# A change to a kernel

A Trainium2 kernel in raw Bass. Each change is traced through the code before it is run; then its result is given, and at the end why.

## The inputs

From the reference program:

~~~python
kernel_name = 'mk_gnn_resnorm_d2_gnn_r32_e14e48'
~~~

The reference program's inputs, by name, type and shape:

~~~text
x: float32 [3125, 64]
src: int32 [100000]
dst: int32 [100000]
edge_attr_3: float32 [100000, 3]
edge_weight1: float32 [100000, 1]
L0_gnn_Wi: float32 [128, 64]
L0_gnn_bi: float32 [128]
L0_gnn_Wq: float32 [4, 128, 128]
L0_gnn_bq: float32 [4, 128]
L0_gnn_Wk: float32 [4, 128, 128]
L0_gnn_bk: float32 [4, 128]
L0_gnn_Wv: float32 [4, 128, 128]
L0_gnn_bv: float32 [4, 128]
L0_gnn_Ws: float32 [4, 128, 128]
L0_gnn_bs: float32 [4, 128]
L0_gnn_Wbeta: float32 [4, 1, 384]
L0_gnn_ln_g: float32 [4, 128]
L0_gnn_ln_b: float32 [4, 128]
L0_gnn_W1: float32 [4, 512, 128]
L0_gnn_b1: float32 [4, 512]
L0_gnn_W2: float32 [4, 128, 512]
L0_gnn_b2: float32 [4, 128]
L0_gnn_Wo: float32 [64, 128]
L0_gnn_bo: float32 [64]
L1_gnn_mw1: float32 [144, 128]
L1_gnn_mb1: float32 [128]
L1_gnn_mw2: float32 [128, 64]
L1_gnn_mb2: float32 [64]
L1_gnn_uw1: float32 [128, 64]
L1_gnn_ub1: float32 [64]
L1_gnn_uw2: float32 [64, 64]
L1_gnn_ub2: float32 [64]
L1_gnn_ln_g: float32 [64]
L1_gnn_ln_b: float32 [64]
~~~

## The kernel

This version passes the check below. Parts that the changes do not touch are left out, as marked.

~~~python
from contextlib import ExitStack
import numpy as np
import concourse.bass as bass
from concourse import mybir
F32 = mybir.dt.float32
BF16 = mybir.dt.bfloat16
I32 = mybir.dt.int32
ALU = mybir.AluOpType
ACT = mybir.ActivationFunctionType
X = mybir.AxisListType.X
P = 128
N = 3125
E = 100000
L = 4
HEADS, DH = 8, 16
HID = HEADS * DH
# ... lines 17 to 29 stand in the diff
KVW = HID + HEADS * VW
BW = 5
# ... lines 32 to 35 left out
HALF = GW // 2
BIG = 1.0e30
START = (RING - 1) * NG + 1
NBASIS = 16
STACK = P // NBASIS
QS, BAND = 2 * HID, KVW
# ... lines 42 to 48 stand in the diff
            return ctx.enter_context(nc.sbuf_tensor(name, shape, dt))
        def sem(name):
            return ctx.enter_context(nc.semaphore(name))
        def sems(name, n):
            return [sem(f"{name}{k}") for k in range(n)]
        bank = [ctx.enter_context(nc.psum_tensor(f"bank{k}", [P, 512], F32)) for k in range(8)]
        kv_table = nc.dram_tensor("kv_table", [NPAD, KVW], F32, kind="Internal").ap()
        src_table = nc.dram_tensor("src_table", [NPAD, HID], F32, kind="Internal").ap()
        flat_dst = nc.dram_tensor("flat_dst", [VC * P * P + P], F32, kind="Internal").ap()
        flat_rst = nc.dram_tensor("flat_rst", [VC * P * P + P], BF16, kind="Internal").ap()
        flat_len = nc.dram_tensor("flat_len", [VC * P * P], F32, kind="Internal").ap()
# ... lines 60 to 69 stand in the diff
        terms = sb("terms", [3 * NG, RING, G * P], BF16)
        ones = sb("ones", [P, P])
# ... lines 72 to 74 left out
        qs = sb("qs", [P, NB, QS])
        acc = sb("acc", [P, NB, HEADS * VW])
        flat_acc = acc[:, :, :].rearrange("p b k -> p (b k)")
# ... lines 78 to 84 stand in the diff
        rst_sum = sb("rst_sum", [P, CHUNKS, 2])
        cont = sb("cont", [1, CHUNKS])
# ... lines 87 to 92 left out
        vec0 = sb("vec0", [P, VEC0_W])
# ... lines 94 to 100 stand in the diff
        u_1 = sb("u_1", [P, 64])
        u_2 = sb("u_2", [64, 64])
        slots = sb("slots", [P, RING, CH, KVW])
        flat_slots = slots[:, :, :, :].rearrange("p a c k -> p (a c k)")
        idx = sb("idx", [P, RING, CH], I32)
        oh = sb("oh", [P, 2, CH, P])
        ohT = sb("ohT", [P, 2, G, P])
# ... lines 108 to 130 left out
        def rows_of(n, width=P):
# ... lines 132 to 150 left out
        row = flat_slots[:, 9000:9000 + 12 * (NB + 1)].rearrange("p (a b) -> p a b", a=12)
        rowi = flat_slots[:, 9400:9400 + 4 * (NB + 1)].bitcast(I32).rearrange("p (a b) -> p a b", a=4)
        vt = flat_slots[:, 9600:9600 + 4 * VC].rearrange("p (a b) -> p a b", a=4)
# ... lines 154 to 158 left out
        rst_r = flat_slots[:, 0:CHUNKS * P // 2].bitcast(BF16).rearrange("p (c e) -> p c e", c=CHUNKS)
        oh_f = oh[:, :, :, :].rearrange("p a c k -> p (a c k)")
        r_dst = oh_f[:, 0:VC * P].rearrange("p (c e) -> p c e", c=VC)
# ... lines 162 to 168 stand in the diff
        r_terms = flat_slots[:, 13000:13000 + 3 * VC * P // 2].bitcast(BF16).rearrange("p (f c e) -> p f c e", f=3, c=VC)
        r_near = flat_slots[:, 2000:2000 + VC * P].rearrange("p (c e) -> p c e", c=VC)
# ... lines 171 to 173 left out
        ld_const, ld_w1, ld_layer, ld_dst = sem("ld_const"), sem("ld_w1"), sem("ld_layer"), sem("ld_dst")
        su_step, su_count, su_idx, su_rows = sem("su_step"), sem("su_count"), sem("su_idx"), sem("su_rows")
        su_flat, su_prev, su_rst, su_tabs = sem("su_flat"), sem("su_prev"), sem("su_rst"), sem("su_tabs")
# ... lines 177 to 179 left out
        in_ps, in_act, s_ps, q_ev, h_ev = sem("in_ps"), sem("in_act"), sem("s_ps"), sem("q_ev"), sem("h_ev")
        ld_q, ld_kv, f2_ps, weighed = sem("ld_q"), sem("ld_kv"), sem("f2_ps"), sem("weighed")
        wo_ps, wo_ev, x_new = sem("wo_ps"), sem("wo_ev"), sem("x_new")
        sums_ready, deviations_ready, x_sums, x_devs = sem("sums_ready"), sem("deviations_ready"), sem("x_sums"), sem("x_devs")
        x_dev = sb("x_dev", [P, BW])
        x_ps, x_out, src_ps, dst_ps, pair_q, pair_s = sem("x_ps"), sem("x_out"), sem("src_ps"), sem("dst_ps"), sem("pair_q"), sem("pair_s")
        r_ps = sem("r_ps")
        t_in, t_ps, t_out = sem("t_in"), sem("t_ps"), sem("t_out")
        m_ps, m_ev, ffn_ps, ffn_act = sem("m_ps"), sem("m_ev"), sem("ffn_ps"), sem("ffn_act")
        h_new, a_ps, a_ev, tab_out, post = sem("h_new"), sem("a_ps"), sem("a_ev"), sem("tab_out"), sem("post")
        act_req, act_ans = sem("act_req"), sem("act_ans")
        node_done, acc_zero = sem("node_done"), sem("acc_zero")
        idx_in = sems("idx_in", RING)
        kv_in = [sems(f"kv_in{k}_", NG) for k in range(RING)]
        slot_free = [sems(f"slot_free{k}_", NG) for k in range(RING)]
        oh_made, sq_spread, ohT_made, q_spread = sem("oh_made"), sem("sq_spread"), sem("ohT_made"), sem("q_spread")
        spread_used, alpha_done, alpha_turned = sem("spread_used"), sem("alpha_done"), sem("alpha_turned")
        rcol_done, fwd_one, bwd_one = sem("rcol_done"), sem("fwd_one"), sem("bwd_one")
        rows_turned, rows_copied, carry_set = sem("rows_turned"), sem("rows_copied"), sem("carry_set")
        carries_packed = sem("carries_packed")
        f_done, b_done, cols_turned, cols_copied = sem("f_done"), sem("b_done"), sem("cols_turned"), sem("cols_copied")
# ... lines 201 to 212 stand in the diff
                   max_done, node_done, ohT_made, oh_made, sq_spread, one_set, out_free,
                   out_ready, post, q_spread, rbf_done, rcol_done, rows_copied, rows_turned,
                   scale_done, shift_done, shift_spread, silu_done, spread_used, sq_done, t_in,
# ... lines 216 to 235 stand in the diff
                sp.dma_start(dst, a[name]).then_inc(ld_const, 16)
# ... lines 237 to 244 left out
            sp.dma_start(flat_dst[0:1].rearrange("(a b) -> a b", a=1), edge_word[:, 0:1]).then_inc(su_dstd, 16)
# ... lines 246 to 252 stand in the diff
            sp.wait_ge(su_rst, 1)
# ... lines 254 to 260 left out
            def stage_indices(k, l, i):
                c = RING * i + k
                sp.wait_ge(spread_used, START + NG * (l * CHUNKS + c - RING + 1))
                sp.dma_start(idx[:, k, :], src_e[:, bass.ds(c * CH, CH)]).then_inc(idx_in[k], 16)
                sp.dma_start(terms[:, k, :], flat_rel[:, bass.ds(c * CH * P, CH * P)].rearrange("f (j x) -> f j x", j=NG))\
                    .then_inc(terms_in[k], 16)
# ... lines 267 to 272 left out
            def load_layer(l):
                sp.wait_ge(h_new, START + 2 * NI * l)
                sp.dma_start(vec0[:, :], a["vec0"][bass.ds(l, 1), :].to_broadcast([P, VEC0_W])).then_inc(ld_layer, 16)
                sp.dma_start(cols[:, :], a["cols"][bass.ds(l * P, P), :]).then_inc(ld_layer, 16)
                sp.dma_start(w_1[:, :], a["w_1"][bass.ds(l * P, P), :]).then_inc(ld_layer, 16)
                sp.dma_start(w_2[:, :, :].rearrange("p a b -> p (a b)"), a["w_2"][bass.ds(l * P, P), :]).then_inc(ld_layer, 16)
            def store_table(l):
                for i in range(NI):
                    sp.wait_ge(a_ev, START + NB * l + BW * (i + 1))
# ... lines 282 to 290 stand in the diff
            sp.wait_ge(su_termsd, 48)
# ... lines 292 to 304 left out
            for i in range(NI):
                sp.wait_ge(pair_s, START + 2 * (i + 1))
# ... lines 307 to 315 stand in the diff
                             dx[:, :, 0:64]).then_inc(out_sent, 16)
# ... lines 317 to 325 left out
        def _(pool):
# ... lines 327 to 329 left out
            for c in range(VC):
                for dst, name in ((rows_i, "src_t"), (rows_d, "dst_t"), (rows_l, "len_t")):
                    pool.indirect_dma_start(dst[:, c, :], None, a[name],
                                            bass.IndirectOffsetOnAxis(ap=vti[:, 0, c:c + 1], axis=0)).then_inc(su_rows, 16)
            uses = [[pool.alloc_register(f"uses{k}_{j}") for j in range(NG)] for k in range(RING)]
# ... lines 335 to 358 stand in the diff
                act.wait_ge(t_ps, START + n + 1)
                act.copy(aT5[:, 0:4 * P], bank[0][:, :]).then_inc(t_out, 1)
                act.copy(aT5[:, 4 * P:GW], bank[1][:, 0:P]).then_inc(t_out, 1)
            def turned_onehots(g, j):
                act.wait_ge(sq_spread, START + NG * g + j + 1)
# ... lines 364 to 366 left out
            def attend_step(l, i, k, ahead):
                g = l * CHUNKS + RING * i + k
                act.wait_ge(rows_turned, START + g + 1)
                act.wait_ge(f_done, START + g)
                act.wait_ge(gap_done, START + g)
                act.copy(f_in[:, :, :, 1:CH + 1], bank[5][0:1, 0:2 * P].rearrange("p (a h t) -> p a h t", a=2, t=CH))\
                    .then_inc(rows_copied, 1)
                act.wait_ge(b_done, START + g)
                act.copy(b_in[:, :, :, 0:CH], bank[5][0:1, 2 * P:4 * P].rearrange("p (a h t) -> p a h t", a=2, t=CH))\
                    .then_inc(rows_copied, 1)
                if ahead:
                    turned_onehots(g + 1, 0)
                act.wait_ge(cols_turned, START + g + 1)
                act.wait_ge(bwd_two, START + g)
                act.copy(icol[:, :], bank[5][:, 0:2]).then_inc(cols_copied, 1)
                if ahead:
                    turned_onehots(g + 1, 1)
                act.wait_ge(shift_spread, START + g + 1)
                act.wait_ge(acc_scaled, START + g)
                act.activation(scale[:, :], bank[5][:, 8:16], ACT.Exp, scale=0.25).then_inc(scale_done, 1)
                act.wait_ge(arg_done, START + g + 1)
                act.wait_ge(ex_turned, START + g)
                act.activation(ex[:, :], bwd[:, :], ACT.Exp, scale=0.25).then_inc(ex_done, 1)
                if ahead:
                    turned_onehots(g + 1, 2)
                    turned_onehots(g + 1, 3)
# ... lines 393 to 403 left out
            def message_step(i, k, ahead):
                c = RING * i + k
                g = L * CHUNKS + c
                if ahead:
                    load_lengths(c + 1, k + 1)
                    distances(RING // 2 * i + (k + 1) // 2 + 1, c + 1, k + 1)
                for j in range(NG):
                    silu(g, k, j)
                    if j + 2 < NG:
                        turned_onehots(g, j + 2)
                if ahead:
                    turned_onehots(g + 1, 0)
                    turned_onehots(g + 1, 1)
                    basis(c + 1, k + 1)
# ... lines 418 to 462 left out
            def sources(i):
                act.wait_ge(src_ps, START + i + 1)
                act.copy(kvst[:, i * BW:i * BW + 4, 0:HID], bank[0][:, :].rearrange("p (b k) -> p b k", b=4)).then_inc(pair_s, 1)
                act.copy(kvst[:, i * BW + 4, 0:HID], bank[1][:, 0:HID]).then_inc(pair_s, 1)
            def layer(l, last):
# ... lines 468 to 478 stand in the diff
                deviations(l, 0)
# ... lines 480 to 504 left out
            distances(1, 0, 0)
# ... lines 506 to 516 stand in the diff
                act.wait_ge(act_req, START + NI * L + 3 * i + 1)
# ... lines 518 to 524 left out
        def _(pe):
            def turn_blocks(n):
                pe.wait_ge(t_in, START + n + 1)
                pe.wait_ge(t_out, START + 2 * n)
                for b in range(BW):
                    mm = pe.transpose(bank[b // 4][:, (b % 4) * P:(b % 4 + 1) * P], tsrc[:, b, :], ident[:, :])
                mm.then_inc(t_ps, 1)
            def times(n, m, weights, width):
                pe.wait_ge(t_out, START + 2 * n + 2)
                pe.wait_ge(m_ev, START + m)
                for b in range(BW):
                    mm = pe.matmul(bank[2 + b // 4][:, (b % 4) * P:(b % 4) * P + width], aT5[0:weights.shape[0], b * P:(b + 1) * P], weights,
                                   start=True, stop=True)
                mm.then_inc(m_ps, 1)
            def spread_terms(g, turn, k, j):
                pe.wait_ge(terms_in[k], 16 * (turn + 1))
                pe.wait_ge(ohT_made, START + NG * g + max(j - 1, 0))
                pe.matmul(bank[j % 2][:, :], spread[:, j, :], terms[:, k, :], start=True, stop=True).then_inc(sq_spread, 1)
            def rows(g, k, j, blocks, basis=None):
                pe.wait_ge(ohT_made, START + NG * g + j + 1)
# ... lines 545 to 551 stand in the diff
                        mm = pe.matmul(o, rbf[:, k % 2, half, :], m_1c[:, q, :],
                                       start=False, stop=True)
                mm.then_inc(q_spread, 1)
# ... lines 555 to 566 stand in the diff
                pe.wait_ge(alpha_done, START + NG * g + NG)
                pe.wait_ge(w_done, START + NG * g)
                pe.transpose(bank[4][:, 0:P], alpha[:, :, :].rearrange("p h t -> p (h t)"), ident[:, :])\
                    .then_inc(alpha_turned, 1)
# ... lines 571 to 577 stand in the diff
                for m, col in enumerate((fwd[:, P - 1:P], rcol[:, 0:1], bwd[:, 0:1], rcol[:, 1:2])):
                    mm = pe.transpose(bank[5][0:1, m * P:(m + 1) * P], col, ident[:, :])
                mm.then_inc(rows_turned, 1)
                if ahead:
                    blocks = block_numbers(c + 1)
                    spread_terms(n, turn_n, kn, 0)
                pe.wait_ge(carries_packed, START + 2 * g + 2)
                pe.wait_ge(rows_copied, START + 2 * g + 2)
                pe.matmul(bank[5][:, 0:1], c_row[:, 0, :], ones[0:1, 0:1], start=True, stop=True)
                pe.matmul(bank[5][:, 1:2], c_row[:, 1, :], ones[0:1, 0:1], start=True, stop=True)\
                    .then_inc(cols_turned, 1)
                if ahead:
                    spread_terms(n, turn_n, kn, 1)
                    rows(n, kn, 0, blocks)
                pe.wait_ge(shift_done, START + g + 1)
                pe.wait_ge(cols_copied, START + g + 1)
                pe.wait_ge(oh_made, START + 2 * g + 1)
                pe.matmul(bank[5][:, 8:16], oh[:, k % 2, 0, :], shift[:, :], start=True, stop=True)\
                    .then_inc(shift_spread, 1)
                if ahead:
                    spread_terms(n, turn_n, kn, 2)
                pe.wait_ge(ex_done, START + g + 1)
                pe.transpose(bank[4][:, P:2 * P], ex[:, :], ident[:, :]).then_inc(ex_turned, 1)
                if ahead:
                    rows(n, kn, 1, blocks)
                    spread_terms(n, turn_n, kn, 3)
                    rows(n, kn, 2, blocks)
                add_up(g, k, 0, HEADS * VW, w_done, g)
                add_up(g, k, 1, HEADS * VW, w_done, g)
                if ahead:
                    rows(n, kn, 3, blocks)
                add_up(g, k, 2, HEADS * VW, w_done, g)
                add_up(g, k, 3, HEADS * VW, w_done, g)
                if ahead:
                    turn_alpha(n)
            def front(g, turn, k, blocks, basis=None):
                spread_terms(g, turn, k, 0)
                spread_terms(g, turn, k, 1)
                for j in range(NG):
                    rows(g, k, j, blocks, basis)
                    if j + 2 < NG:
                        spread_terms(g, turn, k, j + 2)
# ... lines 620 to 626 stand in the diff
                    spread_terms(n, turn_n, kn, 1)
                add_up(g, k, 0, HID + 1, silu_done, c)
                add_up(g, k, 1, HID + 1, silu_done, c)
                if ahead:
                    pe.wait_ge(rbf_done, START + c + 2)
                    rows(n, kn, 0, blocks, c)
                    spread_terms(n, turn_n, kn, 2)
                    rows(n, kn, 1, blocks, c)
                    spread_terms(n, turn_n, kn, 3)
                for j in (2, 3):
                    add_up(g, k, j, HID + 1, silu_done, c)
                    if ahead:
                        rows(n, kn, j, blocks, c)
# ... lines 640 to 715 left out
            def pairs(i):
                pe.wait_ge(x_out, START + 2 * i + 2)
                for b in range(BW):
                    mm = pe.matmul(bank[b // 4][:, b % 4 * P:(b % 4 + 1) * P], xT5[i % 2][:, b, :], m_1[:, 0:HID],
# ... lines 720 to 723 left out
                for b in range(BW):
                    mm = pe.matmul(bank[7 if b < 4 else 4][:, b % 4 * P:(b % 4 + 1) * P], xT5[i % 2][:, b, :],
# ... lines 726 to 737 left out
            def layer(l, last):
# ... lines 739 to 751 stand in the diff
                contract(l, 0, lambda: turn_rows(l, 1, last))
# ... lines 753 to 769 left out
            pe.wait_ge(su_prev, 32)
            with pe.Fori(0, LAST) as l:
                layer(l, False)
            layer(LAST, True)
# ... lines 774 to 785 stand in the diff
                    times(LN_B + 3 * i + k, 3 * i + k, weights[:, :], 64)
        @block.vector
        def _(dve):
# ... lines 789 to 815 left out
            step(dve.tensor_scalar(row[:, 3, :], rp, float(P - 1), None, ALU.add))
            step(dve.tensor_copy(rowi[:, 0, :], row[:, 3, :]))
# ... lines 818 to 839 stand in the diff
            dve.tensor_copy(vti[:, 0, :], vt[:, 2, :]).then_inc(su_idx, 1)
            step(dve.tensor_scalar(vt[:, 1, :], vt[:, 0, :], float(P), None, ALU.mult))
# ... lines 842 to 853 left out
            for k in range(2 * VC):
                c = k % VC
                dve.wait_ge(su_turned, k + 1)
                dst = src_e if k < VC else rel_e
# ... lines 858 to 869 left out
            dve.tensor_copy(vt[:, 3, 3:4], vt[:, 2, 3:4]).then_inc(su_rst, 1)
            dve.wait_ge(su_tabs, 16 * 2 * HEADS)
            step(dve.tensor_reduce(rst_sum[:, :, 0], rst[:, :, :], axis=X, op=ALU.add))
# ... lines 873 to 879 stand in the diff
                step(dve.tensor_scalar(st[2][:, :], st[2][:, :], 1.0 / width, None, ALU.mult))
                step(dve.tensor_tensor(y, y, bcl(st[2][:, :], width), ALU.subtract))
                step(dve.tensor_tensor(z, y, y, ALU.mult))
                dve.tensor_reduce(st[5][:, :], z, axis=X, op=ALU.add).then_inc(act_req, 1)
                dve.wait_ge(act_ans, START + request)
                step(dve.reciprocal(st[6][:, :], st[4][:, :]))
                step(dve.tensor_tensor(y, y, bcl(st[6][:, :], width), ALU.mult))
            def onehots(g, k, c, half):
# ... lines 888 to 902 stand in the diff
                                  ALU.mult).then_inc(spread_used, 1)
            def sum_heads(g, k, j):
                dve.wait_ge(spread_used, START + NG * g + j + 1)
                dve.tensor_reduce(alpha[:, :, j * G:(j + 1) * G].rearrange("p h t -> p t h"),
                                  slots[:, k, j * G:(j + 1) * G, 0:HID].rearrange("p t (h d) -> p t h d", h=HEADS),
# ... lines 908 to 916 stand in the diff
# ... lines 917 to 925 left out
                blocks = block_numbers(c)
# ... lines 927 to 959 left out
# ... lines 960 to 968 stand in the diff
                    sum_heads(n, kn, 0)
                dve.wait_ge(ex_turned, START + g + 1)
                exs = bank[4][:, P:2 * P].rearrange("p (h t) -> p t h", h=HEADS)
                for j in range(NG):
                    vals = slots[:, k, j * G:(j + 1) * G, HID:KVW].rearrange("p t (h k) -> p t h k", h=HEADS)
                    dve.tensor_tensor(vals, vals, bcl(exs[:, j * G:(j + 1) * G, :], VW), ALU.mult).then_inc(w_done, 1)
# ... lines 975 to 1016 stand in the diff
                for b in range(BW):
                    m = BW * i + b
                    dve.wait_ge(a_ps, START + NB * l + m + 1)
                    dve.tensor_tensor(kvst[:, m, :], bank[4 + m % 2 * 3][:, 0:BAND], vec_kv[:, :], ALU.add).then_inc(a_ev, 1)
            def begin_layer(l, step):
# ... lines 1022 to 1039 left out
                        step(ins)
# ... lines 1041 to 1047 stand in the diff
            def attended(l, i, step):
                sums = acc[:, group(i), :].rearrange("p b (h k) -> p b h k", h=HEADS)
# ... lines 1050 to 1116 left out
                    destinations(i - 1)
# ... lines 1118 to 1129 stand in the diff
                    differences(l, i, step)
# ... lines 1131 to 1154 left out
            dve.memset(acc[:, :, :], 0.0).then_inc(acc_zero, 1)
            dve.wait_ge(one_set, START + 1)
            dve.wait_ge(acc_zero, START + L + 1)
            onehots(L * CHUNKS, 0, 0, 0)
            onehots(L * CHUNKS, 0, 0, 1)
# ... lines 1160 to 1172 stand in the diff
                Q1 = NI * L + 2 * i
# ... lines 1174 to 1208 left out
def lay_out(inp):
# ... lines 1210 to 1240 left out
    a["m_1c"] = m_1c.reshape(P, STACK * HID)
# ... lines 1242 to 1248 stand in the diff
    for j in range(NG):
# ... lines 1250 to 1264 left out
~~~

## The check

Each version is built for the chip and then run in the instruction-level simulator with its race detector on. The run must end, and the outputs must be finite and agree with the reference within bounds. A version can fail by a data race, a semaphore race, a deadlock, NaN or inf, wrong values, a read of memory that it has not written, or a refusal by the build. The simulator fills memory that was never written with NaN and refuses most reads of bytes that still belong to an earlier tile.

## Change 1, to the kernel above

~~~diff
--- before.py
+++ after.py
@@ -17,13 +17,13 @@
 NB = -(-N // P)
 NPAD = NB * P
 TILES = -(-E // P) + 2
-SUPERS = (-(-E // P) + NB - 1 + NB) // 2 + 1
+PLACES = -(-E // P) + NB - 1
 CH = 16
 RING = 4
-CHUNKS = RING * (-(-2 * SUPERS // (RING * CH)))
+CHUNKS = -(-PLACES // CH)
 V = CHUNKS * CH
 VC = -(-V // P)
-TURNS = CHUNKS // RING
+FULL, REM = CHUNKS // RING, CHUNKS % RING
 G = 4
 NG = CH // G
 VW = DH + 1
@@ -42,7 +42,8 @@
 VEC0_W = 3 * HID
 VEC1 = {"bo": 0, "mb1": 64, "mb2": 192, "ub1": 256, "ub2": 320, "g": 384, "b": 448}
 VEC1_W = 512
-assert NB % BW == 0 and V >= 2 * SUPERS
+PARTS = ((0, 3), (3, 6), (6, 9), (9, 11), (11, 14), (14, 16))
+assert NB % BW == 0 and REM > 1
 def build_program(nc, a, out):
     with ExitStack() as ctx:
         def sb(name, shape, dt=F32):
@@ -60,10 +61,9 @@
         flat_rel = nc.dram_tensor("flat_rel", [3, VC * P * P], BF16, kind="Internal").ap()
         flat_blk = nc.dram_tensor("flat_blk", [VC * P], I32, kind="Internal").ap()
         ident = sb("ident", [P, P])
-        iota = sb("iota", [P, P])
         eps = sb("eps", [P, 1])
         count = bank[4][:, 3 * P:4 * P]
-        place = sb("place", [P, 2, VC])
+        place = sb("place", [P, VC])
         centers = sb("centers", [P, 1])
         miss = sb("miss", [P, 1])
         spread = sb("spread", [3 * NG, NG, P], BF16)
@@ -78,7 +78,7 @@
         hT = [flat_acc[:, i * GA:i * GA + GW] for i in range(NI)]
         src_e = sb("src_e", [P, VC * P], I32)
         rel_e = sb("rel_e", [P, VC * P])
-        super_blk = sb("super_blk", [1, VC * P // 2], I32)
+        place_blk = sb("place_blk", [1, V], I32)
         resets = sb("resets", [P, 2, CHUNKS, P], BF16)
         rst = resets[:, 0, :, :]
         rst_b = resets[:, 1, :, :]
@@ -94,7 +94,6 @@
         vec_qs = sb("vec_qs", [P, QS])
         vec_kv = sb("vec_kv", [P, KVW])
         vec1 = sb("vec1", [P, VEC1_W])
-        w_i = sb("w_i", [64, HID])
         w_o = sb("w_o", [P, 64])
         m_1 = sb("m_1", [64, 2 * HID])
         m_2 = sb("m_2", [P, 64])
@@ -162,7 +161,8 @@
         r_rel = oh_f[:, 900:900 + VC * P].rearrange("p (c e) -> p c e", c=VC)
         r_ok = oh_f[:, 1800:1800 + VC * P].rearrange("p (c e) -> p c e", c=VC)
         r_prev = oh_f[:, 2700:2700 + VC * P].rearrange("p (c e) -> p c e", c=VC)
-        blk = flat_slots[0:1, 10000:10000 + VC * P].bitcast(I32)
+        iota = flat_slots[:, 10000:10000 + P]
+        w_i = flat_slots[0:64, 10200:10200 + HID]
         r_bf = flat_slots[:, 8000:8000 + VC * P // 2].bitcast(BF16).rearrange("p (c e) -> p c e", c=VC)
         r_src = flat_slots[:, 7000:7000 + VC * P].rearrange("p (c e) -> p c e", c=VC)
         spread_f = flat_slots[0:3 * NG, 12000:12000 + NG * P].rearrange("p (j e) -> p j e", j=NG)
@@ -201,12 +201,12 @@
         gap_done, shift_done, shift_spread, scale_done = sem("gap_done"), sem("shift_done"), sem("shift_spread"), sem("scale_done")
         fwd_two, bwd_two, max_done, arg_done = sem("fwd_two"), sem("bwd_two"), sem("max_done"), sem("arg_done")
         ex_done, ex_turned, w_done = sem("ex_done"), sem("ex_turned"), sem("w_done")
-        acc_scaled, acc_done = sem("acc_scaled"), sem("acc_done")
+        acc_scaled, acc_done, part_ps = sem("acc_scaled"), sem("acc_done"), sem("part_ps")
         len_in, sq_done, rbf_done, ld_basis = sems("len_in", 2), sem("sq_done"), sem("rbf_done"), sem("ld_basis")
         silu_done, one_set = sem("silu_done"), sem("one_set")
         out_free = sem("out_free")
         out_ready, out_sent = sem("out_ready"), sem("out_sent")
-        counted = [sums_ready, deviations_ready, x_sums, x_devs, in_ps, in_act, s_ps, q_ev, h_ev, f2_ps, weighed, wo_ps, wo_ev, x_new, x_ps, x_out, src_ps, dst_ps, r_ps, pair_q, pair_s, a_ev, a_ps, acc_done, acc_scaled, acc_zero, act_ans, act_req,
+        counted = [sums_ready, deviations_ready, x_sums, x_devs, in_ps, in_act, s_ps, q_ev, h_ev, f2_ps, weighed, wo_ps, wo_ev, x_new, x_ps, x_out, src_ps, dst_ps, r_ps, pair_q, pair_s, a_ev, a_ps, acc_done, part_ps, acc_scaled, acc_zero, act_ans, act_req,
                    alpha_done, alpha_turned, arg_done, b_done, bwd_one, bwd_two, carries_packed,
                    carry_set, cols_copied, cols_turned, ex_done, ex_turned, f_done, ffn_act,
                    ffn_ps, fwd_one, fwd_two, gap_done, h_new, m_ev, m_ps,
@@ -216,20 +216,29 @@
                    t_out, t_ps, w_done,
                    *[s for ring in slot_free for s in ring]]
         LN_B = NI * L
+        def turn_of(l, i, k):
+            return l * (FULL + (k < REM)) + i
+        def after(l, i, k):
+            return turn_of(l, i + (k + 1) // RING, (k + 1) % RING)
+        def landed(l, i, k, j):
+            lost = min(max((j + 1) * G - (PLACES - (CHUNKS - 1) * CH), 0), G) if k == REM - 1 else 0
+            short = lost if isinstance(i, int) and i == FULL else 0
+            a_pass = G * turn_of(1, 0, k) - lost
+            return 16 * a_pass * l + (16 * G * (i + 1) - 16 * short if isinstance(i, int) else 16 * G * i + 16 * G)
         def bc(ap, n):
             return ap.unsqueeze(1).to_broadcast([ap.shape[0], n, ap.shape[1]])
         def bcl(ap, n):
             return ap.unsqueeze(len(ap.shape)).to_broadcast([*ap.shape, n])
         def loaded(c, engine):
             _, values = nc.values_load_multi_w_load_instructions(
-                super_blk[0:1, bass.ds(c * (CH // 2), CH // 2)], [engine], min_val=0, max_val=NB - 1,
+                place_blk[0:1, bass.ds(c * CH, CH)], [engine], min_val=0, max_val=NB - 1,
                 skip_runtime_bounds_check_because="setup takes the minimum of every place's block and NB - 1, and counts from 0")
             return values
         block = ctx.enter_context(nc.Block())
         @block.sync
         def _(sp):
             sp.dma_start(su_i, a["dst_t"].rearrange("t e -> (t e)").rearrange("(p t) -> p t", p=P)).then_inc(ld_dst, 16)
-            for dst, name in ((ident[:, :], "ident"), (iota[:, :], "iota"), (place[:, :, :], "place"),
+            for dst, name in ((ident[:, :], "ident"), (iota[:, :], "iota"), (place[:, :], "place"),
                               (centers[:, :], "centers"), (w_i[:, :], "w_i"), (w_o[:, :], "w_o"),
                               (m_1[:, :], "m_1"), (m_2[:, :], "m_2"),
                               (u_1[:, :], "u_1"), (u_2[:, :], "u_2"), (miss[:, :], "miss"), (spread_f, "spread")):
@@ -246,7 +255,7 @@
             sp.dma_start(flat_blk.rearrange("(c p) -> p c", p=P), vti[:, 1, :], allow_slow_non_contiguous=True).then_inc(su_dstd, 16)
             sp.wait_ge(su_dstd, 48)
             sp.dma_start(r_prev, flat_dst[0:VC * P * P].rearrange("(c p e) -> p c e", p=P, e=P)).then_inc(su_prev, 16)
-            sp.dma_start(blk[:, :], flat_blk.rearrange("(a b) -> a b", a=1)).then_inc(su_prev, 16)
+            sp.dma_start(place_blk[:, :], flat_blk[0:V].rearrange("(a b) -> a b", a=1)).then_inc(su_prev, 16)
             sp.wait_ge(su_terms, 1)
             for f in range(3):
                 sp.dma_start(flat_rel[f, :].rearrange("(c p e) -> p c e", p=P, e=P), r_terms[:, f, :, :]).then_inc(su_termsd, 16)
@@ -282,9 +291,11 @@
                     sp.dma_start(kv_table[i * GW:(i + 1) * GW, :].rearrange("(b p) k -> p b k", p=P),
                                  kvst[:, i * BW:(i + 1) * BW, :]).then_inc(tab_out, 16)
             def stage_layer(l):
-                with sp.Fori(0, TURNS) as i:
+                with sp.Fori(0, FULL) as i:
                     for k in range(RING):
                         stage_indices(k, l, i)
+                for k in range(REM):
+                    stage_indices(k, l, FULL)
             load_keys(0)
             load_queries(0)
             sp.wait_ge(su_done, VC * 2)
@@ -307,9 +318,11 @@
                 sp.wait_ge(dst_ps, START + i + 1)
                 sp.dma_start(src_table[i * GW:(i + 1) * GW, :].rearrange("(b p) k -> p b k", p=P),
                              kvst[:, i * BW:(i + 1) * BW, 0:HID]).then_inc(tab_out, 16)
-            with sp.Fori(0, TURNS) as i:
+            with sp.Fori(0, FULL) as i:
                 for k in range(RING):
                     stage_indices(k, L, i)
+            for k in range(REM):
+                stage_indices(k, L, FULL)
             with sp.Fori(0, NI - 1) as i:
                 sp.wait_ge(out_ready, START + i + 1)
                 sp.dma_start(out[bass.ds(i * BW * P, BW * P), :].rearrange("(b p) k -> p b k", p=P),
@@ -335,24 +348,32 @@
             for k in range(RING):
                 for j in range(NG):
                     pool.reg_mov(uses[k][j], 0)
-            def gather_chunk(k, turn, l, table, width):
+            def gather_chunk(k, turn, l, table, width, places=CH):
                 used = [pool.snap(uses[k][j]) for j in range(NG)]
                 pool.wait_ge(tab_out, 16 * NI * (l + 1))
                 pool.wait_ge(idx_in[k], 16 * (turn + 1))
                 for j in range(NG):
-                    pool.wait_ge(slot_free[k][j], START + used[j])
-                    pool.reg_add(uses[k][j], uses[k][j], 1)
-                    for t in range(j * G, (j + 1) * G):
+                    if isinstance(turn, int):
+                        pool.wait_ge(slot_free[k][j], START + turn)
+                    else:
+                        pool.wait_ge(slot_free[k][j], START + used[j])
+                        pool.reg_add(uses[k][j], uses[k][j], 1)
+                    for t in range(j * G, min((j + 1) * G, places)):
                         pool.indirect_dma_start(slots[:, k, t, 0:width], None, table,
                                                 bass.IndirectOffsetOnAxis(ap=idx[:, k, t:t + 1], axis=0))\
                             .then_inc(kv_in[k][j], 16)
+            def gather_rest(l, table, width):
+                for k in range(REM):
+                    gather_chunk(k, turn_of(l, FULL, k), l, table, width, min(CH, PLACES - (RING * FULL + k) * CH))
             with pool.Fori(0, L) as l:
-                with pool.Fori(0, TURNS) as i:
+                with pool.Fori(0, FULL) as i:
                     for k in range(RING):
-                        gather_chunk(k, l * TURNS + i, l, kv_table, KVW)
-            with pool.Fori(0, TURNS) as i:
+                        gather_chunk(k, turn_of(l, i, k), l, kv_table, KVW)
+                gather_rest(l, kv_table, KVW)
+            with pool.Fori(0, FULL) as i:
                 for k in range(RING):
-                    gather_chunk(k, L * TURNS + i, L, src_table, HID)
+                    gather_chunk(k, turn_of(L, i, k), L, src_table, HID)
+            gather_rest(L, src_table, HID)
         @block.scalar
         def _(act):
             def turned(n):
@@ -468,11 +489,11 @@
                 keep_rows(l)
                 for j in range(NG):
                     turned_onehots(l * CHUNKS, j)
-                with act.Fori(0, TURNS - 1) as i:
+                with act.Fori(0, FULL) as i:
                     for k in range(RING):
                         attend_step(l, i, k, True)
-                for k in range(RING):
-                    attend_step(l, TURNS - 1, k, k < RING - 1)
+                for k in range(REM):
+                    attend_step(l, FULL, k, k < REM - 1)
                 act.wait_ge(ld_layer, 64 * (l + 1))
                 gate(l, 0)
                 gate(l, 1)
@@ -506,11 +527,11 @@
             basis(0, 0)
             turned_onehots(L * CHUNKS, 0)
             turned_onehots(L * CHUNKS, 1)
-            with act.Fori(0, TURNS - 1) as i:
+            with act.Fori(0, FULL) as i:
                 for k in range(RING):
                     message_step(i, k, True)
-            for k in range(RING):
-                message_step(TURNS - 1, k, k < RING - 1)
+            for k in range(REM):
+                message_step(FULL, k, k < REM - 1)
             with act.Fori(0, NI) as i:
                 turned(LN_B + 3 * i)
                 turned(LN_B + 3 * i + 1)
@@ -545,7 +566,7 @@
                 pe.wait_ge(spread_used, START + NG * g + max(j - 1, 0))
                 for t in range(G):
                     o = bank[2 + j % 2][:, t * P:(t + 1) * P]
-                    mm = pe.matmul(o, ohT[:, j % 2, t, :], qs[:, blocks[(j * G + t) // 2], 0:HID],
+                    mm = pe.matmul(o, ohT[:, j % 2, t, :], qs[:, blocks[j * G + t], 0:HID],
                                    start=True, stop=basis is None)
                     if basis is not None:
                         q, half = (j * G + t) // (CH // STACK), (j * G + t) % (CH // STACK)
@@ -555,12 +576,18 @@
             def add_up(g, k, j, width, done, base):
                 pe.wait_ge(done, START + NG * base + j + 1)
                 pe.wait_ge(oh_made, START + 2 * g + j // 2 + 1)
-                pe.wait_ge(acc_done, START + (CH // 2) * g + max(2 * j - 2, 0))
                 for t in range(j * G, (j + 1) * G):
-                    o = (t % G) // 2 * HEADS * VW
-                    mm = pe.matmul(bank[6 + j % 2][:, o:o + width], oh[:, k % 2, t, :], slots[:, k, t, HID:HID + width],
-                                   start=(t % 2 == 0), stop=(t % 2 == 1))
-                mm.then_inc(slot_free[k][j], 1)
+                    part = next(m for m in range(len(PARTS)) if PARTS[m][0] <= t < PARTS[m][1])
+                    first, end = PARTS[part]
+                    if t == first:
+                        pe.wait_ge(acc_done, START + CH * g + (PARTS[part - 2][1] if part > 1 else PARTS[part - 2][1] - CH))
+                    o = (t - first) * HEADS * VW
+                    mm = pe.matmul(bank[6 + part % 2][:, o:o + width], oh[:, k % 2, t, :], slots[:, k, t, HID:HID + width],
+                                   start=True, stop=True)
+                    if t % G == G - 1:
+                        mm.then_inc(slot_free[k][j], 1)
+                    elif t == end - 1:
+                        mm.then_inc(part_ps, 1)
             def block_numbers(c):
                 return loaded(c, mybir.EngineType.PE)
             def turn_alpha(g):
@@ -571,7 +598,7 @@
             def attend_step(l, i, k, ahead):
                 c = RING * i + k
                 g = l * CHUNKS + c
-                n, kn, turn_n = g + 1, (k + 1) % RING, l * TURNS + i + (k + 1) // RING
+                n, kn, turn_n = g + 1, (k + 1) % RING, after(l, i, k)
                 pe.wait_ge(fwd_one, START + g + 1)
                 pe.wait_ge(bwd_one, START + g + 1)
                 pe.wait_ge(scale_done, START + g)
@@ -620,7 +647,7 @@
             def message_step(i, k, ahead):
                 c = RING * i + k
                 g = L * CHUNKS + c
-                n, kn, turn_n = g + 1, (k + 1) % RING, L * TURNS + i + (k + 1) // RING
+                n, kn, turn_n = g + 1, (k + 1) % RING, after(L, i, k)
                 if ahead:
                     blocks = block_numbers(c + 1)
                     spread_terms(n, turn_n, kn, 0)
@@ -739,13 +766,13 @@
                 queries(l)
                 blocks = block_numbers(0)
                 pe.wait_ge(h_ev, START + NT * (l + 1))
-                front(l * CHUNKS, l * TURNS, 0, blocks)
+                front(l * CHUNKS, turn_of(l, 0, 0), 0, blocks)
                 turn_alpha(l * CHUNKS)
-                with pe.Fori(0, TURNS - 1) as i:
+                with pe.Fori(0, FULL) as i:
                     for k in range(RING):
                         attend_step(l, i, k, True)
-                for k in range(RING):
-                    attend_step(l, TURNS - 1, k, k < RING - 1)
+                for k in range(REM):
+                    attend_step(l, FULL, k, k < REM - 1)
                 pe.wait_ge(ld_layer, 64 * (l + 1))
                 turn_rows(l, 0, last)
                 expand(l, 0)
@@ -774,12 +801,12 @@
             blocks = block_numbers(0)
             pe.wait_ge(ld_basis, 16)
             pe.wait_ge(rbf_done, START + 1)
-            front(L * CHUNKS, L * TURNS, 0, blocks, 0)
-            with pe.Fori(0, TURNS - 1) as i:
+            front(L * CHUNKS, turn_of(L, 0, 0), 0, blocks, 0)
+            with pe.Fori(0, FULL) as i:
                 for k in range(RING):
                     message_step(i, k, True)
-            for k in range(RING):
-                message_step(TURNS - 1, k, k < RING - 1)
+            for k in range(REM):
+                message_step(FULL, k, k < REM - 1)
             with pe.Fori(0, NI) as i:
                 for k, weights in enumerate((m_2, u_1, u_2)):
                     turn_blocks(LN_B + 3 * i + k)
@@ -818,22 +845,18 @@
             step(dve.tensor_scalar(rowi[:, 1, :], rowi[:, 0, :], 7, None, ALU.arith_shift_right))
             step(dve.tensor_copy(row[:, 4, :], rowi[:, 1, :]))
             step(dve.tensor_tensor(row[:, 5, 0:NB], row[:, 4, 1:NB + 1], row[:, 2, 0:NB], ALU.subtract))
-            step(dve.tensor_scalar(row[:, 3, 0:NB], row[:, 5, 0:NB], 1.0, None, ALU.add))
-            step(dve.tensor_copy(rowi[:, 0, :], row[:, 3, :]))
-            step(dve.tensor_scalar(rowi[:, 1, :], rowi[:, 0, :], 1, None, ALU.arith_shift_right))
-            step(dve.tensor_copy(row[:, 6, 0:NB], rowi[:, 1, 0:NB]))
-            step(dve.tensor_tensor_scan(row[:, 7, 0:NB], ones[:, 0:NB], row[:, 6, 0:NB], 0.0, op0=ALU.mult, op1=ALU.add))
-            step(dve.tensor_tensor(row[:, 8, 0:NB], row[:, 7, 0:NB], row[:, 6, 0:NB], ALU.subtract))
-            step(dve.scalar_tensor_tensor(out=row[:, 9, 0:NB], in0=row[:, 8, 0:NB], scalar=-2.0, in1=row[:, 2, 0:NB],
+            step(dve.tensor_tensor_scan(row[:, 7, 0:NB], ones[:, 0:NB], row[:, 5, 0:NB], 0.0, op0=ALU.mult, op1=ALU.add))
+            step(dve.tensor_tensor(row[:, 8, 0:NB], row[:, 7, 0:NB], row[:, 5, 0:NB], ALU.subtract))
+            step(dve.scalar_tensor_tensor(out=row[:, 9, 0:NB], in0=row[:, 8, 0:NB], scalar=-1.0, in1=row[:, 2, 0:NB],
                                           op0=ALU.mult, op1=ALU.add))
             step(dve.tensor_tensor(row[:, 10, 0:NB - 1], row[:, 9, 1:NB], row[:, 9, 0:NB - 1], ALU.subtract))
             dve.wait_ge(ld_const, 16 * 16)
             step(dve.tensor_copy(count, iota[:, :]))
             for c in range(VC):
                 for k, w in ((0, ones[:, 0:NB]), (1, row[:, 10, 0:NB])):
-                    step(dve.scalar_tensor_tensor(out=row[:, 11, 0:NB], in0=row[:, 7, 0:NB], scalar=place[:, 1, c:c + 1], in1=w,
+                    step(dve.scalar_tensor_tensor(out=row[:, 11, 0:NB], in0=row[:, 7, 0:NB], scalar=place[:, c:c + 1], in1=w,
                                                   op0=ALU.is_le, op1=ALU.mult, accum_out=vt[:, k, c:c + 1]))
-            step(dve.tensor_tensor(vt[:, 2, :], vt[:, 1, :], place[:, 0, :], ALU.add))
+            step(dve.tensor_tensor(vt[:, 2, :], vt[:, 1, :], place[:, :], ALU.add))
             step(dve.tensor_scalar(vt[:, 2, :], vt[:, 2, :], float(TILES - 1), None, ALU.min))
             step(dve.tensor_scalar(vt[:, 3, :], vt[:, 0, :], float(NB - 1), None, ALU.min))
             step(dve.tensor_copy(vti[:, 1, :], vt[:, 3, :]))
@@ -873,7 +896,6 @@
             step(dve.tensor_copy(rst_b[:, :, :], rst_r[:, :, ::-1]))
             step(dve.tensor_reduce(rst_sum[:, :, 1], rst_b[:, :, :], axis=X, op=ALU.add))
             step(dve.tensor_scalar(cont[:, :], rst[0:1, :, 0], -1.0, None, ALU.is_ge))
-            step(dve.tensor_scalar(super_blk[:, :], blk[:, ::2], 0, None, ALU.add))
             def norm(step, width, request):
                 y, z = t1[:, :, 0:width], t2[:, :, 0:width]
                 step(dve.tensor_reduce(st[2][:, :], y, axis=X, op=ALU.add))
@@ -888,15 +910,20 @@
                 H = CH // 2
                 dve.tensor_tensor(oh[:, k % 2, half * H:(half + 1) * H, :], bc(count[:, :], H),
                                   bcl(rel_e[:, bass.ds(c * CH + half * H, H)], P), ALU.is_equal).then_inc(oh_made, 1)
-            def add_part(g, turn, k, s, blocks, width):
-                dve.wait_ge(slot_free[k][s // 2], START + turn + 1)
-                dve.wait_ge(acc_done, START + (CH // 2) * g + s)
-                a_s, o = acc[:, blocks[s], 0:width], s % 2 * HEADS * VW
-                dve.tensor_tensor(a_s, a_s, bank[6 + s // 2 % 2][:, o:o + width], ALU.add).then_inc(acc_done, 1)
+            def add_part(g, turn, k, part, blocks, width):
+                first, end = PARTS[part]
+                if end == CH:
+                    dve.wait_ge(slot_free[k][NG - 1], START + turn + 1)
+                else:
+                    dve.wait_ge(part_ps, START + (len(PARTS) - 1) * g + part + 1)
+                for t in range(first, end):
+                    dve.wait_ge(acc_done, START + CH * g + t)
+                    a_t, o = acc[:, blocks[t], 0:width], (t - first) * HEADS * VW
+                    dve.tensor_tensor(a_t, a_t, bank[6 + part % 2][:, o:o + width], ALU.add).then_inc(acc_done, 1)
             def block_numbers(c):
                 return loaded(c, mybir.EngineType.DVE)
-            def multiply(g, turn, k, j):
-                dve.wait_ge(kv_in[k][j], 16 * G * (turn + 1))
+            def multiply(g, l, i, k, j):
+                dve.wait_ge(kv_in[k][j], landed(l, i, k, j))
                 dve.wait_ge(q_spread, START + NG * g + j + 1)
                 keys = slots[:, k, j * G:(j + 1) * G, 0:HID]
                 dve.tensor_tensor(keys, keys, bank[2 + j % 2][:, :].rearrange("p (t k) -> p t k", t=G),
@@ -908,9 +935,9 @@
                                   axis=X, op=ALU.add).then_inc(alpha_done, 1)
             def attend_step(l, i, k, ahead):
                 c = RING * i + k
-                turn = l * TURNS + i
+                turn = turn_of(l, i, k)
                 g = l * CHUNKS + c
-                n, kn, turn_n = g + 1, (k + 1) % RING, turn + (k + 1) // RING
+                n, kn, i_n = g + 1, (k + 1) % RING, i + (k + 1) // RING
                 dve.wait_ge(rows_turned, START + g)
                 dve.tensor_scalar(rcol[:, :], rst_sum[:, c, :], 0.0, None, ALU.add).then_inc(rcol_done, 1)
                 dve.wait_ge(alpha_turned, START + g + 1)
@@ -960,9 +987,9 @@
                 dve.wait_ge(max_done, START + g + 1)
                 dve.tensor_tensor(bwd[:, :], aT, fwd[:, :], ALU.subtract).then_inc(arg_done, 1)
                 if ahead:
-                    multiply(n, turn_n, kn, 0)
+                    multiply(n, l, i_n, kn, 0)
                 dve.wait_ge(scale_done, START + g + 1)
-                dve.wait_ge(acc_done, START + (CH // 2) * g)
+                dve.wait_ge(acc_done, START + CH * g)
                 a_0 = acc[:, blocks[0], :].rearrange("p (h k) -> p h k", h=HEADS)
                 dve.tensor_tensor(a_0, a_0, bcl(scale[:, :], VW), ALU.mult).then_inc(acc_scaled, 1)
                 if ahead:
@@ -975,42 +1002,42 @@
                 dve.wait_ge(acc_scaled, START + g + 1)
                 for j in range(1, NG):
                     if ahead:
-                        multiply(n, turn_n, kn, j)
-                    add_part(g, turn, k, 2 * j - 2, blocks, HEADS * VW)
+                        multiply(n, l, i_n, kn, j)
+                    if j < 3:
+                        add_part(g, turn, k, 2 * j - 2, blocks, HEADS * VW)
                     if ahead:
                         sum_heads(n, kn, j)
-                    add_part(g, turn, k, 2 * j - 1, blocks, HEADS * VW)
-                for s in (CH // 2 - 2, CH // 2 - 1):
-                    add_part(g, turn, k, s, blocks, HEADS * VW)
-            def messages(g, turn, k, j):
-                dve.wait_ge(kv_in[k][j], 16 * G * (turn + 1))
+                    add_part(g, turn, k, min(2 * j - 1, 4), blocks, HEADS * VW)
+                add_part(g, turn, k, 5, blocks, HEADS * VW)
+            def messages(g, i, k, j):
+                dve.wait_ge(kv_in[k][j], landed(L, i, k, j))
                 dve.wait_ge(q_spread, START + NG * g + j + 1)
                 dve.tensor_tensor(slots[:, k, j * G:(j + 1) * G, HID:2 * HID], slots[:, k, j * G:(j + 1) * G, 0:HID],
                                   bank[2 + j % 2][:, :].rearrange("p (t k) -> p t k", t=G), ALU.add)\
                     .then_inc(spread_used, 1)
             def message_step(i, k, ahead):
                 c = RING * i + k
-                turn = L * TURNS + i
+                turn = turn_of(L, i, k)
                 g = L * CHUNKS + c
-                n, kn, turn_n = g + 1, (k + 1) % RING, turn + (k + 1) // RING
+                n, kn, i_n = g + 1, (k + 1) % RING, i + (k + 1) // RING
                 blocks = block_numbers(c)
-                for s in range(4):
-                    add_part(g, turn, k, s, blocks, HID + 1)
+                add_part(g, turn, k, 0, blocks, HID + 1)
+                add_part(g, turn, k, 1, blocks, HID + 1)
                 if ahead > 1:
                     onehots(n + 1, k, c + 2, 0)
                 if ahead:
-                    messages(n, turn_n, kn, 0)
-                    messages(n, turn_n, kn, 1)
+                    messages(n, i_n, kn, 0)
+                    messages(n, i_n, kn, 1)
+                add_part(g, turn, k, 2, blocks, HID + 1)
+                add_part(g, turn, k, 3, blocks, HID + 1)
+                if ahead:
+                    messages(n, i_n, kn, 2)
                 add_part(g, turn, k, 4, blocks, HID + 1)
                 add_part(g, turn, k, 5, blocks, HID + 1)
-                if ahead:
-                    messages(n, turn_n, kn, 2)
-                add_part(g, turn, k, 6, blocks, HID + 1)
-                add_part(g, turn, k, 7, blocks, HID + 1)
                 if ahead > 1:
                     onehots(n + 1, k, c + 2, 1)
                 if ahead:
-                    messages(n, turn_n, kn, 3)
+                    messages(n, i_n, kn, 3)
             def projected_keys(l, i):
                 dve.wait_ge(ld_kv, 32 * (l + 1))
                 dve.wait_ge(tab_out, 16 * NI * l)
@@ -1041,7 +1068,7 @@
                 dve.wait_ge(acc_zero, START + l + 1)
                 dve.wait_ge(node_done, START + l + 1)
                 for j in range(NG):
-                    multiply(l * CHUNKS, l * TURNS, 0, j)
+                    multiply(l * CHUNKS, l, 0, 0, j)
                     sum_heads(l * CHUNKS, 0, j)
             def group(i):
                 return slice(i * BW, (i + 1) * BW)
@@ -1118,12 +1145,12 @@
             def layer(l, last):
                 step = Steps(post, START + K_LAYER * l)
                 begin_layer(l, step)
-                with dve.Fori(0, TURNS - 1) as i:
+                with dve.Fori(0, FULL) as i:
                     for k in range(RING):
                         attend_step(l, i, k, True)
-                for k in range(RING):
-                    attend_step(l, TURNS - 1, k, k < RING - 1)
-                dve.wait_ge(acc_done, START + (CH // 2) * CHUNKS * (l + 1))
+                for k in range(REM):
+                    attend_step(l, FULL, k, k < REM - 1)
+                dve.wait_ge(acc_done, START + CH * CHUNKS * (l + 1))
                 attended(l, 0, step)
                 attended(l, 1, step)
                 for i in range(2):
@@ -1160,13 +1187,13 @@
             onehots(L * CHUNKS + 1, 1, 1, 0)
             onehots(L * CHUNKS + 1, 1, 1, 1)
             for j in range(NG):
-                messages(L * CHUNKS, L * TURNS, 0, j)
-            with dve.Fori(0, TURNS - 1) as i:
+                messages(L * CHUNKS, 0, 0, j)
+            with dve.Fori(0, FULL) as i:
                 for k in range(RING):
                     message_step(i, k, 2)
-            for k in range(RING):
-                message_step(TURNS - 1, k, RING - 1 - k)
-            dve.wait_ge(acc_done, START + (CH // 2) * CHUNKS * (L + 1))
+            for k in range(REM):
+                message_step(FULL, k, REM - 1 - k)
+            dve.wait_ge(acc_done, START + CH * CHUNKS * (L + 1))
             with dve.Fori(0, NI) as i:
                 bs = bass.ds(i * BW, BW)
                 K = 24
@@ -1242,7 +1269,7 @@
     a["ident"] = np.eye(P, dtype=np.float32)
     a["iota"] = np.tile(np.arange(P, dtype=np.float32), (P, 1))
     v = np.arange(VC * P, dtype=np.float32).reshape(VC, P).T
-    a["place"] = np.stack([v, np.floor(v / 2)], 1).astype(np.float32)
+    a["place"] = v
     n_p = np.arange(P, dtype=np.float32)
     a["miss"] = (1.0 - n_p * n_p)[:, None]
     spread = z(3, NG, NG, P)
~~~

### Trace

1. Hunks in order.
 - Constants: `PLACES`, `CHUNKS`, `FULL`, `REM` replace the supers.
 - `PARTS` is added.
 - `place` becomes [P, VC]; `place_blk` replaces `super_blk`.
 - `iota` and `w_i` move into `flat_slots`; `blk` goes.
 - `part_ps` is added and counted.
 - `turn_of`, `after` and `landed` are added; `loaded` reads 16 numbers.
 - SP loads `place_blk` directly, and staging gets a tail of `REM` chunks.
 - Pool: `gather_rest`, with a shortened last chunk.
 - ACT: loop bounds.
 - PE: block per place, parts in banks 6 and 7, `part_ps`, turns, bounds.
 - DVE setup: the scan runs over tile counts.
 - DVE: `add_part` per part, `landed`, the order in `attend_step` and `message_step`, bounds.
 - Host: `place`.

2. Constants. NB = 25 and ceil(100000/128) = 782, so PLACES = 806, CHUNKS = 51, V = 816, VC = 7, FULL = 12, REM = 3. The assert `REM > 1` holds. The last chunk is c = 50, k = 2, with 806 - 800 = 6 places. The multiplier -1.0 with plain counts matches one block per place.

3. Does `landed` match the gathers? For k = 2, `lost` is 0, 2, 4, 4 for j = 0..3. The tail gathers t = 0..5, which is 4, 2, 0, 0 DMAs. A pass therefore adds 16*(52 - lost), as `a_pass` says, and the last turn is 64*13 - 16*lost. For k = 3, a pass has 12 turns. At i = 11, k = 3 the next is `i + 1` with kn = 0, where lost is 0. Counts agree.

4. Places 6..15 of the last chunk keep turn 11's data. The slot was written by real gathers, so it is not NaN. Is DVE's rewrite of these values ordered after PE's read at turn 11? Part 5 of that chunk waits on `slot_free[k][NG - 1]`, the last matmul of the chunk, and the Trainium skill's TensorE page says matmuls complete in program order. This closes. Their one-hot rows depend on masking code left out.

5. Pool's wait. Symbolic turns use the register, counted once a use. In the final tail the turn is the integer 4*13 + 12 = 64, and the register would also be 64. Agreement.

6. Index staging assumes the previous user of slot k is g - 4. Across layers it is g - 3, because 51 is not a multiple of 4: for c = 0 the wait covers only chunk 47 of the old layer, while slot 0 was used by chunk 48. Is the overwrite of `idx[:, 0]` and `terms[:, 0]` unordered? SP must run `store_table(l)` before `stage_layer(l)`, since staging of c = 4 needs work on tables that `tab_out` announces. `store_table` waits on `a_ev` of layer l, whose DVE work should follow `dve.wait_ge(acc_done, START + CH * CHUNKS * (l + 1))` of the old layer. For the last pass, the `dst_ps` waits on SP stand before the loop. The exact call order is left out, but this looks ordered.

7. `iota` is at 10000..10127 and `w_i` at 10200..10327; `row`, `rowi` and `vt` end below 9630, `spread_f` starts at 12000. Both lie in the former `blk` range. Gathers over them wait for the layer-0 tables. Lines 154 to 158 are left out, so no more can be said.

8. PSUM parts. The largest part has three places: 3*136 = 408 columns of 512. Part p uses bank 6 + p%2. Its first matmul waits for part p-2: for part 0 `PARTS[-2][1] - 16` = -2, part 4 of the previous chunk; for part 1 it is 0, the previous part 5. The part ends are t = 2, 5, 8, 10, 13 and 15; the first five signal `part_ps`, and t = 3, 7, 11, 15 signal `slot_free`. No end among the first five coincides with t%4 = 3, so 5 increments a chunk match `(len(PARTS) - 1) * g`. PE writes and DVE reads of one bank are ordered.

9. Deadlock. In attention DVE takes parts 0, 1 | 2, 3 | 4 | 5. Part 2 needs t = 8, which PE issues after `rows(n, kn, 3)`; that needs only `spread_used` +2, given by multiplies 0 and 1, done earlier. PE's t = 6 needs `acc_done` +3, from part 0. t = 11 needs +9, part 2. No cycle. In `message_step`, parts 2 and 3 come after messages 0 and 1, and PE's `rows` 0 and 1 need only those. No cycle.

10. One-hot buffers in `message_step`. DVE does `add_part(... 0 ...)`, `add_part(... 1 ...)`, then `onehots(n + 1, k, c + 2, 0)`. That writes `oh[:, k % 2, half * H:(half + 1) * H, :]` with H = 8, i.e. t = 0..7 of the same parity buffer that chunk c is using. What shows that PE has finished reading t = 6 and 7?
 - Part 1 is (3, 6). Its wait is `dve.wait_ge(part_ps, START + 5 * g + 2)` in numbers, signalled by the matmul at t = 5.
 - PE reads `oh[:, k % 2, t, :]` for t = 6 and 7 in part 2, after `part_ps` has been signalled. At t = 6 it waits for `acc_done` of 16g + 3, which DVE gives before the write and which holds nothing back on DVE.
 - `onehots` has no wait in its body: it consists of `H = CH // 2` and the `tensor_tensor`.
 - The removed code waited on `slot_free[k][s // 2]`; at s = 3 that was `slot_free[k][1]`, signalled by t = 7. That cover went with the change.

11. Trips. First trip, i = 0, k = 0: chunk 0 reads `oh[:, 0, 6:8]`; DVE writes chunk 2's one-hots into `oh[:, 0, 0:8]` after only t = 0..5 is known done. Middle, c = 22: same, buffer 0. Last, c = 48: `ahead` is 2, so c + 2 = 50 writes buffer 0 likewise. Could an earlier or indirect wait order it? Waits on `acc_done` are on DVE's own increments; `messages(n, i_n, kn, 0)` with its `q_spread` wait comes after the write. `rows(n, kn, 0)` on PE follows t = 7, so that wait would help only if it stood before. Nothing orders the pair. PE usually runs t = 6 and 7 while DVE adds part 1, but that is timing only.

12. Half 1 of the one-hots, t = 8..15, follows part 5, which waits `slot_free[k][3]`; that is ordered. The attention one-hots are in left-out lines and cannot be judged.

13. Weighing. Counts, banks and turns hold. The unordered pair in step 10 occurs in every message step with `ahead > 1`, and a race detector that follows semaphores should report it on any schedule. The values may well come out right. The forecast is a data race on `oh` between the PE matmuls of places 6 and 7 and the DVE one-hot write for the chunk two ahead.

Verdict before the run: it fails with a data race (chance of passing: 9 in 100).

### Result

The version failed with a data race.

~~~text
RaceCondition: Single-core race (core 0)
WRITE(oh) without proper synchronization with prior op READ(oh) which is PE instruction #10070, but this WRITE is only synchronized with PE instructions through #10069.
Prior Instruction I-8322 :  PE Matmult wait:S[acc_done]>=R[PE_tmp_8319] out=[dt.float32@bank6_set:[[512, 128], [1, 129]]] in=[dt.float32@slots_set+1712:[[16896, 128], [1, 129]], dt.float32@oh_set+768:[[4096, 128], [1, 128]]] start_tensor_calc=True stop_tensor_calc=True tile_size=(128, 128) tile_position=(0, 0) 
Current Instruction I-15691 : DVE TensorTensor out=[dt.float32@oh_set:[[4096, 128], [1, 1024]]] in=[dt.float32@bank4_set+384:[[512, 128], [0, 8], [1, 128]], dt.float32@rel_e_set:R[DVE_tmp_15698][[896, 128], [1, 8], [0, 128]]] op=AluOpType.is_equal  update:S[oh_made]++1
~~~

## Trying a fix

Step 10 found this fault. The READ at `oh_set+768` is place 6 (6 * 128), PE #10070; DVE's WRITE covers places 0 to 7. Synchronization through #10069, place 5, is part 1's `part_ps` wait. The repair must supply place 7's completion: `slot_free[k][1]`.

~~~diff
--- before.py
+++ after.py
@@ -1025,4 +1025,5 @@
                 add_part(g, turn, k, 1, blocks, HID + 1)
                 if ahead > 1:
+                    dve.wait_ge(slot_free[k][1], START + turn + 1)
                     onehots(n + 1, k, c + 2, 0)
                 if ahead:
~~~

The matmul of place 7 increments `slot_free[k][1]` once a turn, so the new wait orders both remaining reads of places 0 to 7 before the write. No cycle arises: place 6 needs only `acc_done` of 16g + 3 from part 0, already given. Half 1 is covered by part 5's wait. The remaining risk is a second fault later in the message pass or in left-out lines, which the early stop could have hidden. Chance of passing: 85 in 100.

The patched version passed the check.

The pass confirms the fault, and the run shows no second one; the patched version was not run on a chip. The wait cures it and adds no excess order, since the write fills places 0 to 7. It gives up only the unsafe overlap with places 6 and 7. "needs only `acc_done`" is too narrow: `add_up` also waits on `silu_done` and `oh_made`, both met by place 5. Moving the write after part 2 would also serve.

## Why change 1 failed

The rule, from the code and the message: a buffer that another engine reads may be written again only when its last reads are ordered before the write, by a wait on the last reader or on something ordered after it. Before the change `slot_free[k][s // 2]` at s = 3 gave that order for all eight one-hots. A chip could be harmed too: the Trainium skill's architecture page describes engines that run in parallel and synchronize only through semaphores, so place 6 or 7 could read new one-hots. How often was not run.

The trace in hindsight. Steps 10 and 11 decided it and named the reported pair. Step 9 has two false statements. It says that `rows(n, kn, 3)` "needs only `spread_used` +2", but `rows` also waits on `ohT_made`. It says of `rows` 0 and 1 in the message step that they "need only those" messages. Their `spread_used` wait is +0, so they need no message of the new chunk, but they do need `ohT_made`, and `rbf_done` is waited on before row 0. The finding of no cycle still stands, since the patched version ran to the end. Step 6's "g - 3" across layers holds for slots 0 to 2 only: slot 3 was last used by chunk 47, seven chunks before its next user, and the staging wait covers that use. Step 7's "former `blk` range" holds for the columns only: `blk` lay on partition 0 alone, while `iota` takes 128 partitions and `w_i` 64. Steps 4, 6 and 7 rested partly on left-out lines, and step 6 on a guessed call order; step 12 left the attention one-hots unjudged. The patched version's pass settles these for the simulator only.

To carry over. When accumulation is regrouped and a wait moves from a whole group of matmuls to a shorter part, list each later write to the operands (here the one-hots) that relied on the old wait, and compare its range with the last place the new wait covers.
